# A change to a kernel

A Trainium2 kernel in Tile for eight cores. Each change is traced through the code before it is run; then its result is given, and at the end why.

## The reference

~~~python
import numpy as np
import jax
import jax.numpy as jnp
def _softmax(x, axis=-1):
    return jax.nn.softmax(x, axis=axis)
def _gelu(x):
    return jax.nn.gelu(x, approximate=True)
def _silu(x):
    return jax.nn.silu(x)
def _sigmoid(x):
    return jax.nn.sigmoid(x)
def _layernorm(x, axis=-1, eps=1e-5):
    m = jnp.mean(x, axis=axis, keepdims=True)
    v = jnp.var(x, axis=axis, keepdims=True)
    return (x - m) / jnp.sqrt(v + eps)
def _scatter_add(tgt, idx, src, axis=0):
    return tgt.at[idx].add(src)
def _segment_sum(src, seg, n):
    return jax.ops.segment_sum(src, seg, n)
kernel_name = 'mk_conv_preact_d1_conv_nchw128_9bf02f'
def setup_float32(seed: int = 0):
    np.random.seed(seed)
    _w = jnp.asarray
    def _rec_inputs():
        import jax
        import jax.numpy as jnp
        _gk = jax.random.key(0)
        x = -0.000296 + 1 * jax.random.normal(jax.random.fold_in(_gk, 1), (160, 128, 32, 32), jnp.float32)
        return x
    x = _rec_inputs()
    def _L0_conv_setup():
        import jax, jax.numpy as jnp
        import numpy as np
        N = 5
        IN_CH = 128
        OUT_CH = 128
        K = 3
        STRIDE = 1
        PAD = 1
        RES_DENOS = (3.0, 5.0)
        def _ste_floor(v):
            return v + jax.lax.stop_gradient(jnp.floor(v) - v)
        key = jax.random.key(0)
        kx, ku = jax.random.split(key)
        D = IN_CH * OUT_CH * K * K
        x = jax.random.normal(kx, (160, IN_CH, 32, 32), dtype=jnp.float32)
        U = jax.random.normal(ku, (N, D), dtype=jnp.float32) * jnp.sqrt(2.0 / D).astype(jnp.float32)
        return {'x': x, 'U': U}
    _L0_conv_all = _L0_conv_setup()
    _L0_conv_in = {k: v for k, v in _L0_conv_all.items() if k in ('U', )}
    del _L0_conv_all
    return {
        "x": x,
        "L0_conv_U": _L0_conv_in["U"],
    }
def reference_float32(x, L0_conv_U):
    import jax
    import jax.numpy as jnp
    def _L0_conv_ref(x, U):
        import jax, jax.numpy as jnp
        import numpy as np
        N = 5
        IN_CH = 128
        OUT_CH = 128
        K = 3
        STRIDE = 1
        PAD = 1
        RES_DENOS = (3.0, 5.0)
        def _ste_floor(v):
            return v + jax.lax.stop_gradient(jnp.floor(v) - v)
        beta = jnp.max(U)
        alpha = jnp.min(U)
        s1 = (beta - alpha) / RES_DENOS[0]
        v1 = s1 * _ste_floor(U / s1)
        s2 = s1 / RES_DENOS[1]
        v2 = s2 * _ste_floor((U - v1) / s2)
        w = (v1 + v2).reshape(OUT_CH * N, IN_CH, K, K)
        B, C, H, W = x.shape
        xb = x.reshape(B // N, N * C, H, W)
        act = jax.lax.conv_general_dilated(xb, w, window_strides=(STRIDE, STRIDE), padding=[(PAD, PAD), (PAD, PAD)], dimension_numbers=('NCHW', 'OIHW', 'NCHW'), feature_group_count=N)
        b2, c2, h2, w2 = act.shape
        return act.reshape(b2 * N, c2 // N, h2, w2)
    def _gn(v, G=32, eps=1e-5):
        B_, C_, H_, W_ = v.shape
        g = v.reshape(B_, G, C_ // G, H_, W_)
        m = jnp.mean(g, axis=(2, 3, 4), keepdims=True)
        s = jnp.var(g, axis=(2, 3, 4), keepdims=True)
        return ((g - m) / jnp.sqrt(s + eps)).reshape(v.shape)
    def _ln_c(v, eps=1e-6):
        m = jnp.mean(v, axis=1, keepdims=True)
        s = jnp.var(v, axis=1, keepdims=True)
        return (v - m) / jnp.sqrt(s + eps)
    def _ln_t(v, eps=1e-5):
        m = jnp.mean(v, axis=-1, keepdims=True)
        s = jnp.var(v, axis=-1, keepdims=True)
        return (v - m) / jnp.sqrt(s + eps)
    def _to_tokens(v):
        B_, C_, H_, W_ = v.shape
        return v.reshape(B_, C_, H_ * W_).transpose(0, 2, 1)
    def _from_tokens(t, like):
        B_, C_, H_, W_ = like.shape
        return t.transpose(0, 2, 1).reshape(B_, C_, H_, W_)
    x = x + _L0_conv_ref(_gn(x), L0_conv_U)
    return x
def setup_inputs():
    return {k: jnp.asarray(v).astype(jnp.bfloat16) for k, v in setup_float32(0).items()}
def reference(**inputs):
    out = reference_float32(**{k: v.astype(jnp.float32) for k, v in inputs.items()})
    return jax.tree.map(lambda v: v.astype(jnp.bfloat16), out)
~~~

## The kernel

This version passes the check below.

~~~python
import concourse.bass as bass
import concourse.tile as tile
from concourse import mybir
from concourse.libnrt import get_dma_mask_from_physical, logical_to_physical_core_id, PhysicalAddress
from concourse.masks import make_identity
BF = mybir.dt.bfloat16
F32 = mybir.dt.float32
ET = mybir.EngineType
ALU = mybir.AluOpType
ACTF = mybir.ActivationFunctionType
AX = mybir.AxisListType
N_ARMS = 256
COUNTS = (4, 4, 5, 5, 5)
SLOTS = 3
MAGIC = 1.5 * 2.0**23
AHEAD = 6
def input_shard_spec():
    return {}
POS = [(s, p) for s in range(5) for p in range(COUNTS[s])]
FIRST = [sum(COUNTS[:s]) for s in range(5)]
N_POS = len(POS)
def image_of(rank, j):
    s, p = POS[j]
    shared = 7 * COUNTS[s]
    q = shared + p if rank == 0 else 7 * p + rank - 1
    if q >= 32:
        return None
    return 5 * q + s
OWN = sum(image_of(0, j) is not None for j in range(N_POS))
MSGS = [(j, h, 2 * j + h) for j in range(3) for h in range(2)]
MSGS += [(j, None, (1, 2, 4, 6, 7, 8)[j % 6]) for j in range(3, N_POS)]
N_SEM = 9
GROUPS = (((1,), (2,), (4,), (5, 6), (3,), (7,)), ((1, 2), (4, 5), (3, 6), (7,)))
N_ARRIVED = len(GROUPS[0]) + len(GROUPS[1]) * (N_SEM - 1)
def groups_of(m):
    return GROUPS[min(m, 1)]
def sem_of(r, m):
    (g,) = [i for i, rs in enumerate(groups_of(m)) if r in rs]
    if m == 0:
        return g
    return len(GROUPS[0]) + g * (N_SEM - 1) + MSGS[m][2] - 1
def kernel(tc, ins, outs):
    nc = tc.nc
    x_d = ins["x"].rearrange("b c h w -> c b (h w)")
    u_d = ins["L0_conv_U"].rearrange("n (o k) -> n o k", o=128)
    u_flat = ins["L0_conv_U"].rearrange("n k -> (n k)")
    out_d = outs[0].rearrange("b c h w -> c b (h w)")
    share = 5 * 128 * 1152 // 8
    with (
        tc.sbuf_pool(name="keep", bufs=1) as keep,
        tc.sbuf_pool(name="work", bufs=3) as work,
        tc.psum_pool(name="ps_t", bufs=3) as ps_t,
        tc.psum_pool(name="ps_c", bufs=4) as ps_c,
        tc.psum_pool(name="ps_s", bufs=1) as ps_s,
        tc.manual_schedule(engines={ET.PE, ET.Activation, ET.DVE, ET.SP, ET.Pool}),
    ):
        recv = keep.tile([128, 7, SLOTS * 2048], BF, name="recv")
        every = keep.tile([2, 8, 1], F32, name="every")
        xt = [keep.tile([128, 2048], BF, name=f"x_{i}") for i in range((N_POS + 1) // 2)]
        def part(t, j, h=None):
            at = 1024 * (j % 2)
            return t[:, at : at + 1024] if h is None else t[:, at + 512 * h : at + 512 * h + 512]
        def xs(j, h=None):
            return part(xt[j // 2], j, h)
        ut = [keep.tile([128, 1152], BF, name=f"u_{s}") for s in range(5)]
        wt = [keep.tile([128, 9, 128], BF, name=f"w_{s}") for s in range(5)]
        xp = [keep.tile([128, 34, 34], BF, name=f"xp_{i}") for i in range(4)]
        piece = keep.tile([128, share // 128], BF, name="piece")
        with tc.collective(
            replica_groups=[list(range(8))],
            shared_outs=[recv[:], every[:]],
            sems=N_ARRIVED + SLOTS + 1,
        ) as cc:
            arrived = lambda r, m: cc.sems[sem_of(r, m)]
            ack = cc.sems[N_ARRIVED : N_ARRIVED + SLOTS]
            every_sem = cc.sems[N_ARRIVED + SLOTS]
            def load(items, ranged=False):
                for arm in tc.SwitchCoreId([ET.SP], n=N_ARMS):
                    r = arm.logical % 8
                    if ranged:
                        mine = u_flat[r * share : (r + 1) * share].rearrange("(p f) -> p f", p=128)
                        nc.sync.dma_start(out=piece[:], in_=mine)
                    for it in items:
                        if isinstance(it, tuple):
                            if r:
                                nc.sync.dma_start(out=ut[it[1]][:], in_=u_d[it[1]])
                        elif image_of(r, it) is not None:
                            nc.sync.dma_start(out=xs(it), in_=x_d[:, image_of(r, it), :])
            def target(it):
                return ut[it[1]][:] if isinstance(it, tuple) else xs(it)
            def gate(it):
                if it in scarce:
                    nc.vector.memset(target(it).bitcast(F32), 0.0)
                else:
                    nc.vector.memset(target(it)[:, :2], 0.0)
            load([0], ranged=True)
            nc.sync.dma_start(out=ut[0][:], in_=u_d[0])
            load([1])
            nc.sync.dma_start(out=ut[1][:], in_=u_d[1])
            warm = keep.tile([128, 512], BF, name="warm")
            nc.vector.memset(warm[:], 0.0)
            ones2 = keep.tile([2, 128], BF, name="ones2")
            nc.vector.memset(ones2[:], 1.0)
            half = keep.tile([128, 1], F32, name="half")
            nc.vector.memset(half[:], -0.5 + 2.0**-20)
            eps = keep.tile([128, 1], F32, name="eps")
            nc.vector.memset(eps[:], 1e-5)
            gmask = keep.tile([128, 128], F32, name="gmask")
            nc.vector.memset(gmask[:], 0.25)
            for t in xp:
                nc.vector.memset(t[:, 0:34:33, :], 0.0)
                nc.vector.memset(t[:, :, 0:34:33], 0.0)
            ident = keep.tile([128, 128], BF, name="ident")
            make_identity(nc, ident[:])
            ident15 = keep.tile([128, 128], BF, name="ident15")
            nc.vector.tensor_scalar(out=ident15[:], in0=ident[:], scalar1=15.0, scalar2=None, op0=ALU.mult)
            g3 = gmask[:].rearrange("p (g k) -> p g k", k=4)
            nc.gpsimd.affine_select(
                out=g3, in_=g3, pattern=[[-4, 32], [0, 4]], compare_op=ALU.is_ge,
                fill=0.0, base=0, channel_multiplier=1,
            )
            nc.gpsimd.affine_select(
                out=g3, in_=g3, pattern=[[4, 32], [0, 4]], compare_op=ALU.is_ge,
                fill=0.0, base=3, channel_multiplier=-1,
            )
            folds = [keep.tile([128, 360], BF, name=f"fold_{i}") for i in range(2)]
            part_mask = {}
            for n in (256, 512):
                part_mask[n] = keep.tile([128, 128], F32, name=f"gmask_{n}")
                nc.gpsimd.tensor_scalar(
                    out=part_mask[n][:], in0=gmask[:], scalar1=n / 1024, scalar2=0.0, op0=ALU.mult, op1=ALU.add
                )
            nc.gpsimd.memset(ut[2][:].bitcast(F32), 0.0)
            root = keep.tile([128, 1], F32, name="root")
            nc.scalar.activation(out=root[:], in_=eps[:], func=ACTF.Sqrt)
            def warm_up(n):
                for _ in range(n):
                    pd = ps_c.tile([128, 512], F32, name="ps")
                    nc.tensor.matmul(pd[:], lhsT=warm[:, :128], rhs=warm[:], start=True, stop=True)
            u3 = [u[:].rearrange("p (i t) -> p i t", t=9) for u in ut]
            turned, scaled = {}, {}
            def w_turn(s, c):
                pw = ps_t.tile([128, 3, 128], F32, name="pw")
                for t in range(3):
                    nc.tensor.matmul(pw[:, t, :], lhsT=u3[s][:, :, 3 * c + t], rhs=ident15[:], start=True, stop=True)
                turned[s, c] = pw
            def w_scale(s, a, b, on_dve=False):
                tf = work.tile([128, b - a, 128], F32, name="tf")
                src = turned[s, a // 3][:, a % 3 : a % 3 + b - a, :]
                if on_dve:
                    nc.vector.tensor_scalar(
                        out=tf[:], in0=src, scalar1=inv[:], scalar2=half[:], op0=ALU.mult, op1=ALU.add
                    )
                else:
                    nc.scalar.activation(out=tf[:], in_=src, func=ACTF.Identity, bias=half[:], scale=inv[:])
                scaled[s, a] = tf
            def w_round(s, a, b):
                tf = scaled.pop((s, a))
                nc.vector.tensor_scalar(
                    out=wt[s][:, a:b, :], in0=tf[:], scalar1=MAGIC, scalar2=-MAGIC, op0=ALU.add, op1=ALU.add
                )
            def bn(j, mv, i):
                st = work.tile([128, 2, 6], F32, name="st")
                for h in range(2):
                    nc.vector.bn_stats(out=st[:, h, :], in_=xs(j, h))
                nc.vector.bn_aggr(out=mv[:, i, :], in_=st[:])
                nc.vector.scalar_tensor_tensor(
                    out=mv[:, i, 1:2], in0=mv[:, i, 0:1], scalar=mv[:, i, 0:1], in1=mv[:, i, 1:2],
                    op0=ALU.mult, op1=ALU.add,
                )
            def spread(mv, n):
                pg = ps_s.tile([128, n, 2], F32, name="pt")
                nc.tensor.matmul(pg[:], lhsT=gmask[:], rhs=mv[:], start=True, stop=True)
                return pg
            junk = keep.tile([128, 1024], BF, name="junk")
            def sums(src, mv, i):
                n = src.shape[1]
                for k, func, scale in ((0, ACTF.Identity, 1.0 / 1024), (1, ACTF.Square, 1.0 / 32)):
                    nc.scalar.activation(
                        out=junk[:, :n], in_=src, func=func, scale=scale, accum_out=mv[:, i, k : k + 1]
                    )
            def group_mean(pg, n):
                gm = work.tile([128, n, 2], F32, name="gm")
                nc.vector.tensor_copy(out=gm[:], in_=pg[:])
                return gm
            def deviation(gm, n):
                var = work.tile([128, n], F32, name="var")
                for i in range(n):
                    nc.vector.scalar_tensor_tensor(
                        out=var[:, i : i + 1], in0=gm[:, i, 0:1], scalar=gm[:, i, 0:1], in1=gm[:, i, 1:2],
                        op0=ALU.mult, op1=ALU.subtract,
                    )
                nc.vector.tensor_scalar(
                    out=var[:], in0=var[:], scalar1=0.0, scalar2=-1.0, op0=ALU.min, op1=ALU.mult
                )
                std = work.tile([128, n], F32, name="std")
                nc.scalar.activation(out=std[:], in_=var[:], func=ACTF.Sqrt, bias=eps[:])
                return gm, std
            def scale_bias(gm, std, n):
                rstd = work.tile([128, n], F32, name="rstd")
                nc.vector.reciprocal(out=rstd[:], in_=std[:])
                nb = work.tile([128, n], F32, name="nb")
                nc.vector.scalar_tensor_tensor(
                    out=nb[:], in0=gm[:, :, 0], scalar=-1.0, in1=rstd[:], op0=ALU.mult, op1=ALU.mult
                )
                return [(rstd[:, i : i + 1], nb[:, i : i + 1]) for i in range(n)]
            def normalise(j, ab):
                nc.scalar.activation(
                    out=xp[j % len(xp)][:, 1:33, 1:33], in_=xs(j).rearrange("p (h w) -> p h w", w=32),
                    func=ACTF.Identity, bias=ab[1], scale=ab[0],
                )
            warm_up(8)
            mm = keep.tile([128, 2], BF, name="mm")
            for i, op in enumerate((ALU.max, ALU.min)):
                nc.vector.tensor_tensor(out=folds[i][:], in0=piece[:, :360], in1=piece[:, 360:], op=op)
            for i, op in enumerate((ALU.max, ALU.min)):
                nc.vector.tensor_reduce(out=mm[:, i : i + 1], in_=folds[i][:], axis=AX.X, op=op, negate=i == 1)
            def bn_part(j, src):
                st = keep.tile([128, 6], F32, name=f"st{j}")
                nc.vector.bn_stats(out=st[:], in_=src)
                return st
            st0 = bn_part(0, xs(0)[:, 768:])
            pt = ps_c.tile([2, 128], F32, name="ps")
            nc.tensor.matmul(pt[:], lhsT=mm[:], rhs=ident[:], start=True, stop=True)
            rm = keep.tile([2, 1], F32, name="rm")
            nc.vector.tensor_reduce(out=rm[:], in_=pt[:], axis=AX.X, op=ALU.max)
            cc.remote_dma_broadcast_einops(every[:], rm[:], remote_sem=every_sem, repeat="R p f -> S p R f")
            cc.wait_inc(every_sem, 16, acquire=[every[:]])
            scarce = [j for j in range(N_POS) if any(image_of(r, j) is None for r in range(8))] + [("u", 3), ("u", 4)]
            def clear(n):
                for _ in range(n):
                    nc.gpsimd.memset(target(scarce.pop(0)).bitcast(F32), 0.0)
            clear(8)
            gate(2)
            load(range(2, OWN))
            def bn_moments(st, j):
                mv = keep.tile([128, 1, 2], F32, name=f"mv{j}")
                nc.vector.bn_aggr(out=mv[:, 0, :], in_=st[:])
                nc.vector.scalar_tensor_tensor(
                    out=mv[:, 0, 1:2], in0=mv[:, 0, 0:1], scalar=mv[:, 0, 0:1], in1=mv[:, 0, 1:2],
                    op0=ALU.mult, op1=ALU.add,
                )
                return mv
            def spread_parts(act, dve, n):
                pg = ps_s.tile([128, 1, 2], F32, name="pt")
                nc.tensor.matmul(pg[:], lhsT=part_mask[n][:], rhs=dve[:], start=True, stop=False)
                nc.tensor.matmul(pg[:], lhsT=gmask[:], rhs=act[:], start=False, stop=True)
                return pg
            def square_up(src, mv, i, ks):
                n = src.shape[1]
                for k in ks:
                    nc.scalar.activation(
                        out=junk[:, :n], in_=src, func=(ACTF.Identity, ACTF.Square)[k], scale=(1.0 / 1024, 1.0 / 32)[k],
                        accum_out=mv[:, i, k : k + 1],
                    )
            act0 = keep.tile([128, 1, 2], F32, name="act0")
            act1 = keep.tile([128, 1, 2], F32, name="act1")
            square_up(xs(0)[:, :768], act0, 0, (0, 1))
            dve0 = bn_moments(st0, 0)
            st1 = bn_part(1, xs(1, 0))
            for c in range(2):
                w_turn(0, c)
            pg = spread_parts(act0, dve0, 256)
            w_turn(0, 2)
            warm_up(4)
            mean0 = keep.tile([128, 1], F32, name="mean0")
            nc.vector.tensor_copy(out=mean0[:], in_=pg[:, 0, 0:1])
            var0 = keep.tile([128, 1], F32, name="var0")
            nc.vector.scalar_tensor_tensor(
                out=var0[:], in0=mean0[:], scalar=mean0[:], in1=pg[:, 0, 1:2], op0=ALU.mult, op1=ALU.subtract,
            )
            nc.vector.tensor_scalar(out=var0[:], in0=var0[:], scalar1=0.0, scalar2=-1.0, op0=ALU.min, op1=ALU.mult)
            square_up(xs(1, 1), act1, 0, (0,))
            std0 = keep.tile([128, 1], F32, name="std0")
            nc.scalar.activation(out=std0[:], in_=var0[:], func=ACTF.Sqrt, bias=eps[:])
            square_up(xs(1, 1), act1, 0, (1,))
            dve1 = bn_moments(st1, 1)
            top = keep.tile([2, 1], BF, name="top")
            nc.vector.tensor_reduce(out=top[:], in_=every[:].rearrange("p r f -> p (r f)"), axis=AX.X, op=ALU.max)
            pr = ps_c.tile([128, 1], F32, name="ps")
            nc.tensor.matmul(pr[:], lhsT=ones2[:], rhs=top[:], start=True, stop=True)
            pg1 = spread_parts(act1, dve1, 512)
            warm_up(2)
            rstd0 = keep.tile([128, 1], F32, name="rstd0")
            nc.vector.reciprocal(out=rstd0[:], in_=std0[:])
            inv = keep.tile([128, 1], F32, name="inv")
            nc.vector.reciprocal(out=inv[:], in_=pr[:])
            def image_rows(j, a, b):
                return (
                    xp[j % len(xp)][:, 1 + a : 1 + b, 1:33],
                    xs(j)[:, 32 * a : 32 * b].rearrange("p (h w) -> p h w", w=32),
                )
            dst, src = image_rows(0, 0, 17)
            nc.vector.tensor_scalar(
                out=dst, in0=src, scalar1=mean0[:], scalar2=rstd0[:], op0=ALU.subtract, op1=ALU.mult
            )
            w_scale(0, 0, 1)
            w_scale(0, 1, 3)
            w_round(0, 0, 1)
            w_scale(0, 3, 4, on_dve=True)
            w_round(0, 1, 3)
            w_round(0, 3, 4)
            w_scale(0, 4, 6)
            gm1 = group_mean(pg1, 1)
            w_scale(0, 6, 9)
            w_round(0, 4, 6)
            box = {1: deviation(gm1, 1)}
            nb0 = keep.tile([128, 1], F32, name="nb0")
            nc.vector.scalar_tensor_tensor(
                out=nb0[:], in0=mean0[:], scalar=-1.0, in1=rstd0[:], op0=ALU.mult, op1=ALU.mult
            )
            w_round(0, 6, 9)
            s2 = keep.tile([128, 1], F32, name="s2")
            nc.vector.tensor_scalar(out=s2[:], in0=pr[:], scalar1=1.0 / 15.0, scalar2=None, op0=ALU.mult)
            dst, src = image_rows(0, 17, 32)
            nc.scalar.activation(out=dst, in_=src, func=ACTF.Identity, bias=nb0[:], scale=rstd0[:])
            norm = {}
            before = [[] for _ in range(2 * N_POS)]
            amid = [[] for _ in range(2 * N_POS)]
            after = [[] for _ in range(2 * N_POS)]
            def at(where, k, f, *a, **kw):
                where[k].append(lambda: f(*a, **kw))
            def measure(js):
                mv = box[js[0]] = work.tile([128, len(js), 2], F32, name="mv")
                bn(js[0], mv, 0)
                if len(js) > 1:
                    sums(xs(js[1]), mv, 1)
            def finish(js):
                box[js[0]] = deviation(group_mean(spread(box[js[0]], len(js)), len(js)), len(js))
            def settle(js):
                for j, ab in zip(js, scale_bias(*box[js[0]], len(js))):
                    norm[j] = ab
            def norm_late(j):
                normalise(j, norm[j])
            def measure_act(j):
                box[j] = work.tile([128, 1, 2], F32, name="mv")
                sums(xs(j), box[j], 0)
            at(before, 1, settle, [1])
            at(before, 1, norm_late, 1)
            at(before, 1, measure, [2])
            at(before, 1, measure_act, 3)
            for j in (2, 3):
                at(amid, j, finish, [j])
                at(before, j + 1, settle, [j])
                at(before, j + 1, norm_late, j)
            for j in range(4, N_POS, 2):
                js = [i for i in (j, j + 1) if i < N_POS]
                at(before, 2 * j - 5, measure, js)
                at(amid, 2 * j - 3, finish, js)
                at(before, 2 * j - 2, settle, js)
                at(before, 2 * j - 2, norm_late, j)
                if len(js) > 1:
                    at(before, 2 * j - 1, norm_late, j + 1)
            for s in range(1, 5):
                for c in range(3):
                    k = 2 * FIRST[s] - 6 + c
                    at(before, k, w_turn, s, c)
                    at(before, k, w_scale, s, 3 * c, 3 * c + 3)
                    at(before, k + 1, w_round, s, 3 * c, 3 * c + 3)
            early, late = [("u", 2), 8, 9, 10, 11, 12], [13, ("u", 3), 14, 15, 16, 17, 18, ("u", 4), 19, 20, 21, 22]
            for i, it in enumerate(early):
                at(after, i, gate, it)
            at(before, 8, load, early)
            for i, it in enumerate(late):
                at(after, 5 + i, gate, it)
            at(before, 18, load, late)
            for j in range(N_POS):
                s, _ = POS[j]
                pad = xp[j % len(xp)]
                for h in range(2):
                    for f in before[2 * j + h]:
                        f()
                    ps = ps_c.tile([128, 512], F32, name="ps")
                    for t in range(9):
                        if t == 5:
                            for f in amid[2 * j + h]:
                                f()
                        dy, dx = divmod(t, 3)
                        nc.tensor.matmul(
                            ps[:].rearrange("p (h w) -> p h w", w=32), lhsT=wt[s][:, t, :],
                            rhs=pad[:, 16 * h + dy : 16 * h + dy + 16, dx : dx + 32],
                            start=t == 0, stop=t == 8,
                        )
                    nc.vector.scalar_tensor_tensor(
                        out=xs(j, h), in0=ps[:], scalar=s2[:], in1=xs(j, h), op0=ALU.mult, op1=ALU.add
                    )
                    for f in after[2 * j + h]:
                        f()
            def columns(j, h, base=0):
                at = base + 1024 * (j % 2)
                return slice(at, at + 1024) if h is None else slice(at + 512 * h, at + 512 * h + 512)
            def slot(j):
                return j // 2 % SLOTS * 2048
            def bank(j):
                return j // 2
            for arm in tc.SwitchCoreId([ET.Pool, ET.SP], n=N_ARMS):
                me = arm.logical % 8
                chip = arm.logical - me
                phys = lambda rank: PhysicalAddress.from_phys(
                    logical_to_physical_core_id(chip + rank, arm.node_id_4), node_id=arm.node_id_4
                )
                if me:
                    to = phys(0)
                    mask = get_dma_mask_from_physical(arm.pa.phys, to.phys)
                    owned = SLOTS - 1
                    for m, (j, h, _) in enumerate(MSGS):
                        if image_of(me, j) is None:
                            continue
                        if bank(j) > owned:
                            owned = bank(j)
                            cc.wait_inc(ack[owned % SLOTS], 1, block_collective=True)
                        cc.remote_dma(
                            recv[:, me - 1, columns(j, h, slot(j))], xt[j // 2][:, columns(j, h)],
                            remote_sem=arrived(me, m), pid=to.pnc, routing_id=to.rid, dma_engine_mask=mask,
                        )
                else:
                    cc.wait_entry_barrier(synchronizes=[recv[:]])
                    for m, (j, h, _) in enumerate(MSGS):
                        rows = slice(0, 1024) if h is None else slice(512 * h, 512 * h + 512)
                        if image_of(0, j) is not None:
                            nc.sync.dma_start(out=out_d[:, image_of(0, j), rows], in_=xs(j, h))
                        for g in groups_of(m):
                            rs = [r for r in g if image_of(r, j) is not None]
                            if rs:
                                cols = columns(j, h, slot(j))
                                mine = recv[:, rs[0] - 1 : rs[-1] : max(rs[-1] - rs[0], 1), cols]
                                count = sum(
                                    get_dma_mask_from_physical(phys(r).phys, arm.pa.phys).bit_count() for r in rs
                                )
                                cc.wait_inc(
                                    arrived(rs[0], m), count, acquire=[recv[:, r - 1, cols] for r in rs]
                                )
                                bs = [image_of(r, j) for r in rs]
                                nc.sync.dma_start(
                                    out=out_d[:, bs[0] : bs[-1] + 1 : max(bs[-1] - bs[0], 1), rows], in_=mine
                                )
                            if j % 2 == 0 or h == 0:
                                continue
                            for r in g:
                                if all(image_of(r, i) is None for i in range(N_POS) if bank(i) == bank(j) + SLOTS):
                                    continue
                                back = get_dma_mask_from_physical(arm.pa.phys, phys(r).phys)
                                at = slot(j)
                                cc.remote_sem_update(
                                    ack[bank(j) % SLOTS], pid=phys(r).pnc, routing_id=phys(r).rid,
                                    dma_engine_mask=back & -back, release=[recv[:, r - 1, at : at + 2048]],
                                )
~~~

## The check

Each version is built for the chip and then run in the instruction-level simulator with its race detector on. The run must end, and the outputs must be finite and agree with the reference within bounds. A version can fail by a data race, a semaphore race, a deadlock, NaN or inf, wrong values, a read of memory that it has not written, or a refusal by the build. The simulator fills memory that was never written with NaN and refuses most reads of bytes that still belong to an earlier tile. Tile gives a tile its slot at its first write; tiles of one tag take their slots in the order in which the code first writes them, while other ready work may be reordered; a deadlock over slots is found when the kernel is built.

## Change 1, to the kernel above

~~~diff
--- before.py
+++ after.py
@@ -27,10 +27,10 @@
         return None
     return 5 * q + s
 OWN = sum(image_of(0, j) is not None for j in range(N_POS))
-MSGS = [(j, h, 2 * j + h) for j in range(3) for h in range(2)]
-MSGS += [(j, None, (1, 2, 4, 6, 7, 8)[j % 6]) for j in range(3, N_POS)]
-N_SEM = 9
-GROUPS = (((1,), (2,), (4,), (5, 6), (3,), (7,)), ((1, 2), (4, 5), (3, 6), (7,)))
+MSGS = [(j, h, 2 * j + h) for j in range(4) for h in range(2)]
+MSGS += [(j, None, (1, 2, 4, 6, 8, 9)[j % 6]) for j in range(4, N_POS)]
+N_SEM = 10
+GROUPS = (((1,), (2,), (4,), (5, 6), (3,), (7,)), ((1, 2), (4, 5, 6), (3, 7)))
 N_ARRIVED = len(GROUPS[0]) + len(GROUPS[1]) * (N_SEM - 1)
 def groups_of(m):
     return GROUPS[min(m, 1)]
~~~

### Trace

1. Hunk, line by line.
 - `MSGS` first line: `range(3)` becomes `range(4)`, so image position 3 goes as two half messages with indices 6 and 7.
 - `MSGS` second line: the table becomes (1, 2, 4, 6, 8, 9), from position 4 on.
 - `N_SEM` goes from 9 to 10, which sizes `cc.sems`.
 - `GROUPS[1]` goes from four groups to three: (1, 2), (4, 5, 6), (3, 7). This touches `sem_of`, the waits, the `mine` slice and the output DMA.

2. Semaphore index range. `N_ARRIVED` = 6 + 3·9 = 33, and the total is 33 + 3 + 1 = 37. For m ≥ 1, `sem_of` gives 6 + 9g + idx − 1 with idx 1 to 9: group 0 takes 6..14, group 1 takes 15..23, group 2 takes 24..32. Only m = 0 has idx 0, and it takes the `GROUPS[0]` branch. There is no overlap with `ack`, which starts at 33.

3. Does the reuse of an index let two messages meet one wait? Position 0 has idx 0, 1; position 1 has 2, 3; position 2 has 4, 5; position 3 has 6, 7. Position 4 gives `j % 6` = 4, idx 8; position 5 idx 9; position 6 idx 1; position 7 idx 2; position 8 idx 4; position 9 idx 6; position 10 idx 8; position 11 idx 9. Position 6 is bank 3, and its sender first passes `cc.wait_inc(ack[owned % SLOTS], 1, block_collective=True)`. That ack leaves rank 0 only at j = 1, h = 1, after the wait on idx 1 (m = 1) and those on idx 2 and 3. Position 8 likewise follows the ack of bank 1, after idx 4 to 7. Position 10 follows bank 2. The later cycle repeats with a distance of six positions, three banks. No mixing is found.

4. Is the ack for bank 1 sent once, now that j = 3 has halves? `if j % 2 == 0 or h == 0: continue` skips j = 3, h = 0 and lets h = 1 through, once per rank. For j ≥ 5 odd, h is None and passes. The count agrees with the sender's single wait per bank.

5. Are the halves of position 3 addressed alike on both sides? `columns(3, 0, 2048)` is 3072..3584 and `columns(3, 1, 2048)` is 3584..4096; sender and receiver both use `columns(j, h, slot(j))`. Rank 0's own store uses `rows` 0..512 and 512..1024 with `xs(3, h)`. These match.

6. Does the three-member group survive the slicing? The line is `recv[:, rs[0] - 1 : rs[-1] : max(rs[-1] - rs[0], 1), cols]`. For a pair (1, 2): 0:2:1 selects rows 0, 1. For (3, 7): 2:7:4 selects 2 and 6. For (4, 5, 6) the step is 6 − 4 = 2, so 3:6:2 selects rows 3 and 5, ranks 4 and 6. Row 4, rank 5, is left out.

7. Does the output side disagree in shape, so that the build stops? For j = 1, s = 0, p = 1, `image_of(r, 1)` is 5·(7 + r − 1): rank 4 gives 50, rank 5 gives 55, rank 6 gives 60. `bs[0] : bs[-1] + 1 : max(bs[-1] - bs[0], 1)` is 50:61:10, images 50 and 60. Both sides have two images, so the DMA is legal in shape, and image 55 receives no store.

8. Does any other line store rank 5's data? Rank 5 sends its images only into `recv`; its `if me:` arm has no write to `out_d`. At m = 0 the group is (5, 6), 4:6:1, which stores rows 0..512 of position 0. From m = 1 on, every rank 5 message is awaited but never stored. Middle trip, j = 9 (s = 2, p = 1): 57, 62, 67 step 10 again drops 62. Last trip, j = 22 (p = 4): ranks 5 and 6 give q ≥ 32, so rs = [4], a single row, stored correctly.

9. Can the wait for three hang? `count` sums the mask bits over all of `rs`, including rank 5, and rank 5 does send. It completes; the acks go to all three ranks.

10. The finding is certain on every schedule: nearly all of rank 5's images in `out_d` are never written. No kernel instruction reads those bytes, so no refusal inside the run is expected. Unwritten memory holds NaN by the check's terms, so the output is expected to be non-finite there. Wrong finite values would follow only if the output tensor starts at something else. The forecast is NaN in the output.

Verdict before the run: it produces NaN or inf (chance of passing: 3 in 100).

### Result

The version gave wrong values.

~~~text
AssertionError: relative error 3.489167e-01 > 2e-2
assert 0.34891668906604034 < 0.02
~~~

## Trying a fix

Steps 6 and 7 found it: (4, 5, 6) is cut with its whole span as step. Rank 5 has 20 images; all but half of position 0 stay unwritten, 19.5 of 160. If those read zero, sqrt(19.5 / 160) is about 0.349, as printed: likely zeros, not NaN. Both slices need the neighbour distance.

~~~diff
--- before.py
+++ after.py
@@ -424,5 +424,6 @@
                             if rs:
                                 cols = columns(j, h, slot(j))
-                                mine = recv[:, rs[0] - 1 : rs[-1] : max(rs[-1] - rs[0], 1), cols]
+                                gaps = max(len(rs) - 1, 1)
+                                mine = recv[:, rs[0] - 1 : rs[-1] : max((rs[-1] - rs[0]) // gaps, 1), cols]
                                 count = sum(
                                     get_dma_mask_from_physical(phys(r).phys, arm.pa.phys).bit_count() for r in rs
@@ -433,5 +434,5 @@
                                 bs = [image_of(r, j) for r in rs]
                                 nc.sync.dma_start(
-                                    out=out_d[:, bs[0] : bs[-1] + 1 : max(bs[-1] - bs[0], 1), rows], in_=mine
+                                    out=out_d[:, bs[0] : bs[-1] + 1 : max((bs[-1] - bs[0]) // gaps, 1), rows], in_=mine
                                 )
                             if j % 2 == 0 or h == 0:
~~~

For (4, 5, 6) the slices become 3:6:1 and, at position 1, 50:61:5, three rows and three images. Pairs and single ranks keep their old slices. The store now reads rank 5's row after its acquire and before the ack that releases it. The new risk is that real read meeting a later write; the ack already orders that. The printed error matches the missing images alone, so a hidden second fault is unlikely. Chance of passing: 95 in 100.

The patched version passed the check.

The pass confirms that with `gaps` the three-row store writes rank 5's images within the bound, and that no race or second fault showed; the patched version was not run on a chip. It does not confirm that the output starts as zeros. The patch cures the fault, adds no ordering instruction and gives up no part of the change. It serves evenly spaced ranks, as every printed group has; (1, 2, 5) would again be cut wrongly.

## Why change 1 failed

A strided slice names a whole group only if its step is the distance between neighbours. Last minus first is that distance for two members and, with the floor of 1, harmless for one. This is slice arithmetic in the code. Before the change every group had at most two ranks, which protected both lines. On a chip the same stores would be missing, by the code, leaving whatever the output buffer held (not run).

The trace in hindsight. Steps 6 to 8 reached the cause; step 10 chose the wrong symptom. It said "Unwritten memory holds NaN by the check's terms" and carried that to the external output without showing that `out_d` is filled so. The printed code does not settle that fill; the message shows a finite error. Step 10 named wrong finite values as the alternative and ranked it second.

Step 8 also miscounts position 9: rank 4 has q = 7 + 3 = 10, so the images are 52, 57, 62 and 57 is dropped, not "57, 62, 67" with 62 dropped.

Steps 3 and 9 treat `cc.wait_inc` at rank 0 as a wait that runs. By default it does not itself run as a wait: it announces the count and binds later accesses of `acquire=`. In the failing version no three-rank store read rank 5's row under its count; whether `release=` alone orders the ack there is not printed, and the message reports no race. In the patched version the store reads that row between the `acquire=` and the `release=`.

To carry over. When a group grows past two members, write out the elements that a first-to-last strided slice selects on both sides of the DMA; equal shapes do not show that every member is moved. Before forecasting NaN from a missing store, check whether the NaN fill is known to cover the output tensor.
